# A change to a kernel

A Trainium2 kernel in raw Bass. Each change is traced through the code before it is run; then its result is given, and at the end why.

## The inputs

From the reference program:

~~~python
kernel_name = 'mk_flamingo_gated_d2_seqx_r8_1cd242'
~~~

The reference program's inputs, by name, type and shape:

~~~text
x: float32 [32, 128, 128]
ctx_1024: float32 [32, 77, 128]
g_xattn: float32 [2]
g_ffn: float32 [2]
L0_xattn_wq: float32 [128, 1024]
L0_xattn_wk: float32 [128, 1024]
L0_xattn_wv: float32 [128, 1024]
L0_xattn_wo: float32 [1024, 128]
L0_xattn_bo: float32 [128]
L0_xattn_w1: float32 [128, 512]
L0_xattn_b1: float32 [512]
L0_xattn_w2: float32 [512, 128]
L0_xattn_b2: float32 [128]
L0_xattn_ln1_g: float32 [128]
L0_xattn_ln1_b: float32 [128]
L0_xattn_ln2_g: float32 [128]
L0_xattn_ln2_b: float32 [128]
L0_ffn_gate_w: float32 [64, 128]
L0_ffn_gate_bias: float32 [64]
L0_ffn_Wg: float32 [64, 88, 128]
L0_ffn_Wu: float32 [64, 88, 128]
L0_ffn_Wd: float32 [64, 128, 88]
L0_ffn_Sg: float32 [176, 128]
L0_ffn_Su: float32 [176, 128]
L0_ffn_Sd: float32 [128, 176]
L1_xattn_Wq: float32 [32, 128]
L1_xattn_bq: float32 [32]
L1_xattn_Wk: float32 [32, 128]
L1_xattn_bk: float32 [32]
L1_xattn_Wv: float32 [128, 128]
L1_xattn_bv: float32 [128]
L1_ffn_scale: float32 [128]
L1_ffn_gate_w: float32 [16, 128]
L1_ffn_gate_b: float32 [16]
L1_ffn_mlp1_w: float32 [16, 256, 128]
L1_ffn_mlp1_b: float32 [16, 256]
L1_ffn_mlp2_w: float32 [16, 128, 128]
L1_ffn_mlp2_b: float32 [16, 128]
~~~

## The kernel

This version passes the check below. Parts that the changes do not touch are left out, as marked.

~~~python
import math
from contextlib import ExitStack
import numpy as np
import concourse.bass as bass
from concourse import mybir
F32 = mybir.dt.float32
BF16 = mybir.dt.bfloat16
I32 = mybir.dt.int32
U32 = mybir.dt.uint32
ALU = mybir.AluOpType
ACT = mybir.ActivationFunctionType
AX_X = mybir.AxisListType.X
# ... lines 13 to 23 left out
CHUNKS = 2
TC = B // CHUNKS
G = 4
GC = TC // G
# ... lines 28 to 36 left out
class Steps:
# ... lines 38 to 47 left out
    def loop(self, lo, hi, body, per):
        start = self.base + self.k
        with self.eng.Fori(lo, hi) as i:
            self.base, self.k = (i - lo) * per + start, 0
            body(i)
            assert self.k == per, self.k
        self.base, self.k = start + (hi - lo) * per, 0
def build(nc, a):
    one = lambda i: bass.ds(i, 1)
    ctx = ExitStack()
    with ctx:
# ... lines 59 to 92 left out
        TE = sb("TE", [P, CHUNKS, 2], I32)
        TER = sb("TER", [1, CHUNKS * SLOTS], I32)
# ... lines 95 to 156 left out
        xs = [nc.dram_tensor(f"sorted_rows{c}", [SLOTS * P, D], F32).ap() for c in range(CHUNKS)]
        ys = [nc.dram_tensor(f"sorted_out{c}", [SLOTS * P, D], F32).ap() for c in range(CHUNKS)]
        te_d = nc.dram_tensor("slot_experts", [CHUNKS, SLOTS], I32).ap()
# ... lines 160 to 162 left out
        ld_x = [sem(f"ld_tokens{i}") for i in range(CHUNKS)]
# ... lines 164 to 440 left out
        def layer2_pe(pe):
# ... lines 442 to 526 left out
            pe.wait_ge(e_hte, CHUNKS * SS)
            pe.wait_ge(e_ye, CHUNKS * SS)
# ... lines 529 to 564 left out
        def _(sp):
# ... lines 566 to 576 left out
            for c in range(1, CHUNKS):
                lo, hi = chunk_tiles(c)
                sp.dma_start(X[:, lo:hi, :], a["x"][:, lo:hi, :]).then_inc(ld_x[c], 16)
                sp.dma_start(CTX[:, lo:hi, :], a["ctx"][:, lo:hi, :]).then_inc(ld_x[c], 16)
# ... lines 581 to 586 left out
            for c in range(CHUNKS):
# ... lines 588 to 594 left out
            for c in range(CHUNKS):
# ... lines 596 to 614 left out
                for q in range(SS // 4 - 1):
                    four(q)
                    if c == 0:
                        if q == 2:
                            sp.wait_ge(t_rw, CHUNKS)
# ... lines 620 to 640 left out
        def _(pool):
# ... lines 642 to 650 left out
            def scatter(c):
                pool.wait_ge(t_rw, c + 1)
                pool.wait_ge(zeroed, 16 * CHUNKS)
# ... lines 654 to 667 left out
            def gather(c):
                lo, hi = chunk_tiles(c)
                for i in range(2):
                    pool.wait_ge(e_st[i], 16 * (SS // 2) * (c + 1))
                for b in range(lo, hi):
# ... lines 673 to 680 left out
            for c in range(CHUNKS):
                shared(c)
                scatter(c)
            for c in range(CHUNKS):
                gather(c)
        @block.scalar
        def _(act):
# ... lines 688 to 693 left out
            def attention(c):
                lo, hi = chunk_tiles(c)
# ... lines 696 to 725 left out
                with act.Fori(lo, hi - 1) as b:
# ... lines 727 to 735 left out
                out2(a_qt, a_qte, QT, hi - 1)
                out2(a_p, a_pe, PB, hi - 1)
                g_out(hi - 1, 0)
                g_out(hi - 1, 1)
            def mlp(c):
                lo, hi = c * GC, (c + 1) * GC
# ... lines 742 to 752 left out
                with act.Fori(lo, hi - 1) as g:
# ... lines 754 to 805 left out
            def experts(c):
# ... lines 807 to 817 left out
                def y_out(i, u, first=False):
                    act.wait_ge(e_y, o + i + 1)
                    if not first:
# ... lines 821 to 829 left out
                def body(i, r, first=False):
                    x_out(i + 2)
                    silu(i + 1, (r + 1) % 2)
                    hT_out(i, r % 2)
                    y_out(i - 1, (r - 1) % 2, first)
                body(1, 1, c == 0)
                body(2, 2, c == 0)
                with act.Fori(0, (SS - 8) // 4) as q:
                    for r in range(4):
                        body(q * 4 + (3 + r), 3 + r)
                i = 3 + (SS - 8)
                while i + 2 < SS:
                    body(i, i % 4)
# ... lines 843 to 849 left out
            for c in range(CHUNKS):
# ... lines 851 to 853 left out
            for c in range(CHUNKS):
# ... lines 855 to 857 left out
        def _(dve):
# ... lines 859 to 883 left out
                S.done(v.tensor_tensor(mean, f(1), f(4), ALU.add))
                S.done(v.tensor_tensor(t[:, 0], f(1), f(4), ALU.subtract))
                S.step(v.tensor_tensor(w[:, 1], f(2), f(5), ALU.add))
                S.done(v.tensor_scalar(mean, mean, 0.5, None, ALU.mult))
                S.step(v.scalar_tensor_tensor(t[:, 0], t[:, 0], 0.25, t[:, 0], ALU.mult, ALU.mult))
                S.step(v.scalar_tensor_tensor(w[:, 1], w[:, 1], 1.0 / D, t[:, 0], ALU.mult, ALU.add))
                S.step(v.tensor_scalar(w[:, 0], w[:, 1], EPS, None, ALU.add))
                if twice:
                    S.step(v.scalar_tensor_tensor(w[:, 1], w[:, 0], EPS, w[:, 1], ALU.mult, ALU.add))
                guess(inv[:, 0:n], w[:, 0:n], t[:, 0:n])
                if part is None:
                    newton(inv[:, 0:n], w[:, 0:n], t[:, 0:n])
            def bn(src, dst, places):
                v.memset(PAUSE[:], 0.0)
                for i, j in zip(*places):
                    ins = v.bn_stats(dst[:, i, :], src[:, j, :])
                S.done(ins)
            mean, rstd = ST[:, 0, :], ST[:, 1, :]
            k = slice(0, NC_CTX)
            def tile_stats(tiles, rms=False, part=None):
                S.wait()
                norms(BS[:, tiles, :], mean[:, tiles], ST[:, 1:3, tiles], ST[:, 3:7, tiles], rms, part)
            def input_stats(b, i):
                v.bn_stats(BSX[:, 0, i, :], X[:, b, :])
                return v.bn_stats(BSX[k, 1, i, :], CTX[:, b, :])
            def stats_of(tiles):
                for t in range(tiles.start, tiles.stop):
                    ins = input_stats(t, t)
                S.done(ins)
            def attention_stats(tiles):
                S.wait()
                norms(BSX[:, :, tiles, :], STX[:, 0, :, tiles], STX[:, 1:3, :, tiles], STW[:, :, :, tiles], True)
            def attention(c):
                lo, hi = chunk_tiles(c)
                meanx, rstdx, bothx = (STX[:, i, 0, :] for i in range(3))
                meanc, rstdc = (STX[k, i, 1, :] for i in range(2))
                def z(b):
                    i = b - lo
                    v.tensor_scalar(ZT[:, 0:D], X[:, b, :], meanx[:, one(i)], bothx[:, one(i)], ALU.subtract, ALU.mult)
                    v.tensor_scalar(ZC, CTX[:, b, :], meanc[:, one(i)], rstdc[:, one(i)],
                                    ALU.subtract, ALU.mult).then_inc(a_z, 1)
                def next_z(b):
                    dve.wait_ge(a_t, b)
                    z(b)
                def next_stats(b):
                    S.done(input_stats(b + TC, b - lo))
                def residual(b):
                    i = b - lo
                    S.step(v.tensor_scalar(Y[:, b, :], X[:, b, :], meanx[:, one(i)], rstdx[:, one(i)],
                                           ALU.subtract, ALU.mult))
                    S.done(v.tensor_tensor(Y[:, b, :], Y[:, b, :], ROWS[:, R_BO:R_BO + D], ALU.add))
                def vn(b):
                    i = b - lo
                    S.step(v.tensor_scalar(VN, CTX[:, b, :], meanc[:, one(i)], rstdc[:, one(i)],
                                           ALU.subtract, ALU.mult))
                    S.step(v.tensor_tensor(VN, VN, ROWS[k, R_LN1G:R_LN1G + D], ALU.mult))
                    v.tensor_tensor(VN, VN, ROWS[k, R_LN1B:R_LN1B + D], ALU.add).then_inc(a_vn, 1)
                def normalise(b, j, n, squares, src, dst, done):
                    h = slice(j * H, (j + 1) * H)
                    dve.wait_ge(a_sq, b * 2 + (1 + j))
                    v.tensor_reduce(N2[0:n, h], squares.rearrange("p (h d) -> p h d", h=H), AX_X,
                                    ALU.add).then_inc(a_n2, 1)
                    dve.wait_ge(a_rt, b * 2 + (1 + j))
                    S.step(v.tensor_scalar(RN[0:n, h], RN[0:n, h], 1e-12, None, ALU.max))
                    S.step(v.reciprocal(RN[0:n, h], RN[0:n, h]))
                    v.tensor_tensor(dst.rearrange("p (h d) -> p h d", h=H), src.rearrange("p (h d) -> p h d", h=H),
                                    RN[0:n, h].unsqueeze(2).to_broadcast([n, H, DH]), ALU.mult).then_inc(done, 1)
                def queries(b):
                    normalise(b, 0, P, SQQ, bank(1, 2), QN, a_qn)
                def keys(b):
                    normalise(b, 1, NC_CTX, SQK[k, :], bank(3, 2, 0, NC_CTX), KN[k, :], a_kn)
                def y(b):
                    dve.wait_ge(a_o, b + 1)
                    v.tensor_tensor(Y[:, b, :], bank(7)[:, 0:D], Y[:, b, :], ALU.add).then_inc(a_y, 1)
                    dve.wait_ge(a_y, b + 2)
                    bn(Y, BS, ([b - lo], [b]))
                z(lo)
                if c == 0:
                    dve.wait_ge(ld_x[0], 32)
                    stats_of(slice(G, TC))
# ... lines 964 to 976 stand in the diff
                def body(b, last=False):
                    if not last:
                        next_z(b + 2)
                    if c + 1 < CHUNKS:
                        next_stats(b)
                    residual(b)
                    queries(b + 1)
                    dve.wait_ge(a_p, b + 1)
                    vn(b + 1)
                    keys(b + 1)
                    if last:
                        residual(b + 1)
                        tile_stats(slice(0, TC - 2))
# ... lines 990 to 996 stand in the diff
                y(hi - 1)
            def mlp(c):
                lo, hi = c * GC, (c + 1) * GC
                def z(g):
                    for t in range(G):
                        i = (g - lo) * G + t
                        ins = v.tensor_scalar(ZT[:, t * D:(t + 1) * D], Y[:, g * G + t, :], mean[:, one(i)],
                                              rstd[:, one(i)], ALU.subtract, ALU.mult)
                    ins.then_inc(m_z, 1)
                def x(g):
                    dve.wait_ge(m_o, g + 1)
                    tiles = bass.ds(g * G, G)
                    tmp = TMP.rearrange("p (t d) -> p t d", t=G)
                    S.step(v.tensor_tensor(tmp, bank(5).rearrange("p (t d) -> p t d", t=G), Y[:, tiles, :], ALU.add))
                    S.step(v.tensor_tensor(tmp, tmp, ROWS[:, R_B2:R_B2 + D].unsqueeze(1).to_broadcast([P, G, D]),
                                           ALU.add))
                    v.scalar_tensor_tensor(X[:, tiles, :], tmp, TG[:, 0:1], X[:, tiles, :], ALU.mult,
                                           ALU.add).then_inc(m_x, 1)
                    dve.wait_ge(m_x, g + 2)
                    bn(X, BS, ([(g - lo) * G + t for t in range(G)], [g * G + t for t in range(G)]))
                z(lo)
                dve.wait_ge(m_t, lo + 1)
                z(lo + 1)
                tile_stats(slice(TC - 2, TC))
                if c + 1 < CHUNKS:
                    attention_stats(slice(0, TC))
                def body(g):
                    dve.wait_ge(m_t, g + 2)
                    z(g + 2)
                    x(g)
                S.loop(lo, hi - 2, body, 3)
                x(hi - 2)
                dve.wait_ge(m_z, hi)
                tile_stats(slice(0, TC - G))
                x(hi - 1)
            def route(c):
                lo, hi = c * GC, (c + 1) * GC
                if c:
                    for i in range(2):
                        dve.wait_ge(p_sc[i], 16 * TOPK * (TC // 2) * c)
                else:
                    dve.wait_ge(zeroed, 16 * CHUNKS)
                def z(i):
                    for t in range(i * G, (i + 1) * G):
                        ins = v.tensor_scalar(XR[:, t, :], X[:, c * TC + t, :], mean[:, one(t)],
                                              rstd[:, one(t)], ALU.subtract, ALU.mult)
                    ins.then_inc(r_z, 1)
                z(0)
                z(1)
                z(2)
                tile_stats(slice(TC - G, TC))
                z(3)
                for i in range(GC):
                    choose(c, i)
            def choose(c, i):
                t3 = lambda x: x.rearrange("p (t e) -> p t e", t=G)
                rs, rc, ra = (x[:, 256 * i:256 * (i + 1)] for x in (RS, RC, RA))
                C = t3(rc)
                dve.wait_ge(t_s, c * GC + i + 1)
                S.step(v.tensor_tensor(C, t3(rs), ROWS[:, R_GBIAS:R_GBIAS + E].unsqueeze(1).to_broadcast([P, G, E]),
                                       ALU.add))
                N = G * NG
                c8 = rc.rearrange("p (n w) -> p n w", w=8)
                hi0, lo0 = (RB[:, 128 * k:128 * (k + 1)].rearrange("p (n w) -> p n w", w=4) for k in range(2))
                hi1, lo1, m1 = (RB[:, 256 + 64 * k:320 + 64 * k].rearrange("p (n w) -> p n w", w=2) for k in range(3))
                S.done(v.tensor_tensor(hi0, c8[:, :, 0:4], c8[:, :, 4:8], ALU.max))
                S.step(v.tensor_tensor(lo0, c8[:, :, 0:4], c8[:, :, 4:8], ALU.min))
                S.done(v.tensor_tensor(hi1, hi0[:, :, 0:2], hi0[:, :, 2:4], ALU.max))
                S.done(v.tensor_tensor(m1, hi0[:, :, 0:2], hi0[:, :, 2:4], ALU.min))
                S.step(v.tensor_tensor(lo1, lo0[:, :, 0:2], lo0[:, :, 2:4], ALU.max))
                S.step(v.tensor_tensor(lo1, lo1, m1, ALU.max))
                g12, gout = (RK[:, 48 * k:48 * (k + 1)].rearrange("p (t g) -> p t g", t=G) for k in range(2))
                g8, gl, gm = (RK[:, 96 + 32 * k:128 + 32 * k] for k in range(3))
                pair = lambda x, k: x[:, :, k].rearrange("p (t g) -> p t g", t=G)
                gl3, gm3, g83 = (x.rearrange("p (t g) -> p t g", t=G) for x in (gl, gm, g8))
                S.done(v.memset(g12[:, :, NG:NG + TOPG], GONE))
                S.done(v.tensor_tensor(g12[:, :, 0:NG], pair(hi1, 0), pair(hi1, 1), ALU.max))
                S.done(v.tensor_tensor(gm3, pair(hi1, 0), pair(hi1, 1), ALU.min))
                S.step(v.tensor_tensor(gl3, pair(lo1, 0), pair(lo1, 1), ALU.max))
                S.step(v.tensor_tensor(gl, gl, gm, ALU.max))
# ... lines 1077 to 1105 left out
            def chosen_scores(c):
                sm = RK[:, 512:512 + TC]
                S.step(v.tensor_tensor(t16(RS), t16(RS), SELB[:, :, :], ALU.mult))
                S.step(v.tensor_reduce(sm, t16(RS), AX_X, ALU.add))
                S.step(v.tensor_scalar(sm, sm, 1e-20, None, ALU.add))
                S.step(v.reciprocal(sm, sm))
                S.done(v.tensor_scalar(NSC[:, c * TC:(c + 1) * TC], sm, 2.5, TG[:, 1:2], ALU.mult, ALU.mult))
            nt, end, base = (NT[:, i, :] for i in range(3))
            def slot_counts(c):
                dve.wait_ge(t_rout, (c + 1) * NRK)
                S.wait()
                sh = [P, E, TC]
                big = RS.rearrange("p (e j) -> p e j", e=E)
                S.step(v.tensor_tensor(big, end.unsqueeze(2).to_broadcast(sh),
                                       CON[:, C_STEP:C_STEP + TC].unsqueeze(1).to_broadcast(sh), ALU.is_gt))
                S.done(v.tensor_reduce(nt, big, AX_X, ALU.add))
            def slot_table(c):
                S.wait()
                S.step(v.tensor_tensor_scan(end, NT[:, 3, :], nt, 0.0, ALU.mult, ALU.add))
                S.step(v.tensor_tensor(base, end, nt, ALU.subtract))
                S.done(v.tensor_scalar(base, base, -float(P), BIG, ALU.mult, ALU.add))
                n = SLOTS // 2
                for j in range(2):
                    w = RS[0:n, 64 * j:64 * j + 64]
                    S.done(v.tensor_scalar(w, end[0:n], CON[0:n, C_SLOT + j:C_SLOT + j + 1], None, ALU.is_le))
                S.wait()
                S.step(v.tensor_reduce(NT[0:n, 0, 0:2], RS[0:n, 0:128].rearrange("p (j e) -> p j e", j=2), AX_X, ALU.add))
                v.tensor_scalar(TE[0:n, c, :], NT[0:n, 0, 0:2], E - 1.0, None, ALU.min).then_inc(t_te, 1)
            def positions():
                S.wait()
                S.step(v.tensor_tensor(t16(RA), base.unsqueeze(1).to_broadcast([P, TC, E]), t16(RA), ALU.subtract))
                S.done(v.tensor_tensor(t16(RA), t16(RA), SELB[:, :, :], ALU.mult))
            def eight_positions():
                S.wait()
                for t in range(TC):
                    ins = v.max(t16(RK[:, 0:TC * 8])[:, t, :], t16(RA)[:, t, :])
                S.done(ins)
            def rows_of_positions(c):
                pos = POS[:, c * TC * TOPK:(c + 1) * TC * TOPK]
                slot, r4 = (RS[:, 128 * i:128 * (i + 1)].bitcast(U32) for i in range(2))
                S.wait()
                S.step(v.tensor_scalar(pos, RK[:, 0:TC * 8], -1.0, BIG, ALU.mult, ALU.add))
                S.done(v.tensor_scalar(slot, pos, 7, G - 1, ALU.logical_shift_right, ALU.bitwise_and))
                S.step(v.tensor_scalar(r4, pos, P - 1, 2, ALU.bitwise_and, ALU.logical_shift_left))
                S.step(v.tensor_tensor(slot, slot, r4, ALU.bitwise_or))
                S.step(v.tensor_scalar(pos, pos, 9, 9, ALU.logical_shift_right, ALU.logical_shift_left))
                v.tensor_tensor(pos, pos, slot, ALU.bitwise_or).then_inc(t_rw, 1)
                dve.wait_ge(t_rw, c + 1)
# ... lines 1154 to 1164 left out
            def experts(c):
# ... lines 1166 to 1177 left out
                if not c:
                    last = CHUNKS - 1
                    chosen_scores(last)
                    slot_counts(last)
                    slot_table(last)
                    positions()
                    eight_positions()
                    rows_of_positions(last)
                h(0, 0)
                def body(i, r):
                    h(i + 1, (r + 1) % 4)
                done = 0
                if c:
                    done = 3 * 12
                    dve.wait_ge(r_x, CHUNKS * GC)
                    start = (c - 1) * TC
                    def twelve(q):
                        for r in range(12):
                            body(q * 12 + r, r % 4)
# ... lines 1197 to 1200 left out
                    S.loop(0, 3, twelve, 16 + 3 * 12)
                    b = start + 12
                    for i in range(done, SS - 4):
                        body(i, i % 4)
# ... lines 1205 to 1210 left out
                if done < SS - 4:
                    def four(q):
                        for r in range(4):
                            body(q * 4 + r, r)
                    S.loop(done // 4, SS // 4 - 1, four, 3 * 4)
                if c:
                    body(SS - 4, 0)
                    add_to_x(b, start)
                    body(SS - 3, 1)
                    add_rows(b + 1, (b + 1) % 4)
                    body(SS - 2, 2)
                    add_to_x(b + 1, start)
                    tile_stats(slice(0, TC))
                else:
                    for i in range(SS - 4, SS - 1):
                        body(i, i % 4)
# ... lines 1227 to 1232 left out
            for c in range(CHUNKS):
# ... lines 1234 to 1237 left out
            for c in range(CHUNKS):
# ... lines 1239 to 1241 left out
        def _(pe):
# ... lines 1243 to 1251 left out
            def attention(c):
                lo, hi = chunk_tiles(c)
# ... lines 1254 to 1299 left out
                with pe.Fori(lo, hi - 1) as b:
# ... lines 1301 to 1307 left out
                qT(hi - 1)
                p(hi - 1)
                g(hi - 1)
                o(hi - 1)
# ... lines 1312 to 1316 left out
            def mlp(c):
                lo, hi = c * GC, (c + 1) * GC
# ... lines 1319 to 1332 left out
                with pe.Fori(lo, hi - 1) as g:
# ... lines 1334 to 1336 left out
                down(hi - 1)
            def route(c):
                lo, hi = c * GC, (c + 1) * GC
# ... lines 1340 to 1362 left out
                def down(i):
# ... lines 1364 to 1367 left out
                    else:
                        pe.wait_ge(t_s, hi)
# ... lines 1370 to 1405 left out
            def experts(c):
# ... lines 1407 to 1442 left out
                def body(i, r):
                    gu(i + 1, (r + 1) % 4)
                    T(i + 2, (r + 2) % 4)
                    hT(i)
                    down(i - 1, (r - 1) % 2)
                body(1, 1)
                body(2, 2)
                with pe.Fori(0, (SS - 8) // 4) as q:
                    for r in range(4):
                        body(q * 4 + (3 + r), (3 + r) % 4)
                i = 3 + (SS - 8)
                while i + 2 < SS:
                    body(i, i % 4)
# ... lines 1456 to 1462 left out
            for c in range(CHUNKS):
# ... lines 1464 to 1473 left out
            for c in range(CHUNKS):
# ... lines 1475 to 1537 left out
~~~

## The check

Each version is built for the chip and then run in the instruction-level simulator with its race detector on. The run must end, and the outputs must be finite and agree with the reference within bounds. A version can fail by a data race, a semaphore race, a deadlock, NaN or inf, wrong values, a read of memory that it has not written, or a refusal by the build. The simulator fills memory that was never written with NaN and refuses most reads of bytes that still belong to an earlier tile. The race detector takes semaphore waits and drains, with what follows from them, as order. Queue order serves between TensorE's matmuls and transposes, except in the row-tile case below; on another engine it does not order a compute instruction's write after an earlier compute instruction's read, whatever the distance. It also counts as data races, when nothing orders them, two engines on one PSUM bank and 32-partition quadrant, reads included; two matmuls from different row tiles of one tiling mode into one bank and quadrant; and two Pool instructions in which different Q7 cores both read or both write the same 16 partitions, the cores being counted from each operand's start partition. A wait on an engine's compute instruction covers its earlier compute instructions. Most reads of SBUF or PSUM bytes last written under another tensor's name are refused, padding included.

## Change 1, to the kernel above

~~~diff
--- before.py
+++ after.py
@@ -964,13 +964,6 @@
                     attention_stats(slice(G, TC))
                     dve.wait_ge(ld_rows, 16)
                 vn(lo)
-                if c:
-                    chosen_scores(c - 1)
-                    slot_counts(c - 1)
-                    slot_table(c - 1)
-                    positions()
-                    eight_positions()
-                    rows_of_positions(c - 1)
                 queries(lo)
                 keys(lo)
                 next_z(lo + 1)
@@ -990,7 +983,20 @@
                     y(b)
                 if c + 1 < CHUNKS:
                     dve.wait_ge(ld_x[c + 1], 32)
-                S.loop(lo, hi - 2, body, 10 if c + 1 < CHUNKS else 9)
+                first = lo
+                if c:
+                    body(lo)
+                    slot_counts(c - 1)
+                    slot_table(c - 1)
+                    body(lo + 1)
+                    positions()
+                    body(lo + 2)
+                    eight_positions()
+                    rows_of_positions(c - 1)
+                    body(lo + 3)
+                    chosen_scores(c - 1)
+                    first = lo + 4
+                S.loop(first, hi - 2, body, 10 if c + 1 < CHUNKS else 9)
                 body(hi - 2, True)
                 if c + 1 < CHUNKS:
                     next_stats(hi - 1)
~~~

### Trace

1. Hunks in order.
 - Hunk 1 removes six calls from `attention(c)` for `c` = 1, between `vn(lo)` and `queries(lo)`: `chosen_scores`, `slot_counts`, `slot_table`, `positions`, `eight_positions`, `rows_of_positions`. Among what they touch are RS, RA, SELB, NT, TE, RK, POS, NSC, and the semaphores t_rout, t_te, t_rw.
 - Hunk 2 peels `body(lo)` to `body(lo + 3)` for `c` = 1 and places the calls between them. `chosen_scores(c - 1)` now comes last. The loop starts at `first`.

2. Loop arithmetic. The slices `256 * i` with G = 4 give E = 64. The 128-column `slot` beside `TC * 8` gives TC = 16. For `c` = 1, lo = 16 and hi = 32. Bodies 16 to 19 are peeled, the loop runs 20 to 29, then come `body(30, True)` and `y(31)`. Every tile is visited once. `Steps.loop` takes `start = self.base + self.k` after the peeled steps and uses `(i - lo) * per` with its own lo = 20, so the count continues. `per` stays 9 for `c` = 1. The `one(i)` helper takes Python integers, as in `body(hi - 2, True)`. For `c` = 0, `first = lo` and nothing changes.

3. Does a removed wait matter? The block's waits (`dve.wait_ge(t_rout, (c + 1) * NRK)`, `S.wait()`, `dve.wait_ge(t_rw, c + 1)`) move with it. Could a later t_te or t_rw close a cycle? Pool's `scatter(c)` waits on t_rw, and SP waits for `t_rw` at CHUNKS inside its later loop. The DVE bodies need a_t, a_sq, a_rt, a_p, a_o, which come from PE and ACT in attention. The PE and ACT lines around the start of attention(1) are left out, so no cycle can be shown from print.

4. Data of the moved helpers, in their new order. `slot_counts(0)` reads `end` and writes `nt`. `slot_table(0)` begins with `S.wait()`, reads `nt`, and writes `end`, `base` and TE. `positions` reads `base`, RA and SELB. `eight_positions` reads RA and writes RK. `rows_of_positions` reads RK. The visible peeled bodies write ZT, ZC, Y, VN, N2, RN, QN, KN, BS and PAUSE, which are other names. This chain survives the spreading.

5. `chosen_scores(0)` is the one whose relative order changed. It reads
 `S.step(v.tensor_tensor(t16(RS), t16(RS), SELB[:, :, :], ALU.mult))`,
 then sums into `sm` and writes NSC. It needs the router scores that `choose` reads as `rs` out of RS. Who wrote RS last before it now?
 `slot_counts`: `big = RS.rearrange("p (e j) -> p e j", e=E)` with `sh = [P, E, TC]`, which is 64 × 16 = 1024 columns, all of RS. The `ALU.is_gt` result is 0 or 1. Next, `slot_table` writes comparisons in columns 0:128 of the lower partitions. Then `rows_of_positions` writes integer `slot` and `r4` into columns 0:256. The scores of chunk 0 are gone by the time of the new call. Before the change, `chosen_scores` ran first, so it saw them.

6. Could the scores be refilled in between? Nothing visible on DVE restores them, and the next use of RS for scores belongs to route(1), after attention. SELB is intact but only selects. Lines 1154 to 1164 are left out, yet they follow the overwrite and have no printed source of scores.

7. What numbers result? For tiles 4 to 15, column 64t + e' holds `count[4t + e'//16] > step[e' % 16]`. About 16·128·8 / 64 = 256 rows per expert gives ones at two or three steps in sixteen. A token whose eight chosen columns all miss them is common, roughly a quarter. For tiles 0 to 3 the small integers read as fp32 are subnormals, near 0. Then `sm` = 0 + 1e-20, `v.reciprocal` gives 1e20, and NSC is about 2.5e20 times TG.

8. Where does NSC go? The adding lines are left out, but experts(1) runs `add_to_x(b, start)` for chunk 0 (`start = (c - 1) * TC` = 0) and then `tile_stats(slice(0, TC))`. Values near 1e19 squared and summed over a row exceed 3.4e38, so the variance becomes inf, and the `guess` and `newton` arithmetic makes inf or NaN of it. Were the routed sum or TG very small, the result would instead be finite and wrong.

9. Race check on the new reads: `rows_of_positions` and `chosen_scores` are both DVE, with `S.step` and `S.wait` chains in `body(lo + 3)` between them. The overwrite is ordered, so the failure lies in the data. No operand's engine or memory changed, and there is no growth in space.

10. Weighing: the certain fault on every schedule is RS overwritten before `chosen_scores(0)`. The likely first appearance is overflow to inf or NaN through the 1e20 reciprocal; plain wrong values come second. A hidden cycle on t_te or t_rw is a remote third.

Verdict before the run: it produces NaN or inf (chance of passing: 3 in 100).

### Result

The version produced NaN or inf.

~~~text
NonfiniteError: sb_BS has 984 nonfinite elements, 48.046875%
~~~

## Trying a fix

Step 5 found this fault, and steps 7 and 8 its spread. The percentage implies 2048 elements; P times TC is also 2048, so the 984 likely belong to a one-field read of `BS` in `tile_stats(slice(0, TC))` of `experts(1)`. `chosen_scores(c - 1)` must precede `slot_counts(c - 1)`.

~~~diff
--- before.py
+++ after.py
@@ -987,4 +987,5 @@
                 if c:
                     body(lo)
+                    chosen_scores(c - 1)
                     slot_counts(c - 1)
                     slot_table(c - 1)
@@ -995,5 +996,4 @@
                     rows_of_positions(c - 1)
                     body(lo + 3)
-                    chosen_scores(c - 1)
                     first = lo + 4
                 S.loop(first, hi - 2, body, 10 if c + 1 < CHUNKS else 9)
~~~

`chosen_scores` again reads the scores before anything overwrites RS, and its own `S.step` waits order the overwrite after that read. The helpers stay spread among the peeled bodies. `S` counts the same instructions, and the `vn` steps in `body(lo)` precede the moved reads. The failing run likely reached `experts(1)`, so a deadlock from the later t_te or t_rw is unlikely. A left-out reader or a race hidden behind the bad numbers is the remaining risk. Chance of passing: 92 in 100.

The patched version passed the check.

The run confirms that reading the scores before RS becomes scratch removes the fault; the patched version was not run on a chip. The patch cures it and adds no wait. It gives up only the late place of `chosen_scores(c - 1)`. `body(lo + 3)` stays peeled with no helper after it. Directly before `body(lo)` would likely serve too. The place named for the nonfinite values remains likely, since the run did not test it.

## Why change 1 failed

The deciding rule comes from the code: RS holds chunk 0's router scores until their reader has run, and is scratch afterwards. Before the change, the six calls stood in one block that began with `chosen_scores(c - 1)`, so the reader preceded all three helpers that write RS. DVE follows the same order on a chip, so a chip would compute the same corrupted scales (not run).

The trace in hindsight. The verdict was right, and by the real cause. Step 5 decided it. Step 7's numbers recount: 256 rows per expert, and with 2.5 ones in 16 a miss of all eight is 0.844^8, about 0.26. Together with tiles 0 to 3 that gives about 44% of tokens, near the reported 48%. Step 9 slips in naming an `S.wait` in `body(lo + 3)`, whose printed lines show only `S.step` and `S.done` (`tile_stats`, which has one, runs only with `last`). Step 7's two or three steps rest on unprinted thresholds; step 8's "Values near 1e19" and the path through `add_to_x` rest on left-out lines and a guess about TG. The message settles that doubt in favour of nonfinite values. Step 3's doubt about moved waits is settled for the simulator: the patched version also runs bodies before the t_te and t_rw increments.

To carry over. When calls that share a scratch buffer are reordered, list each call's reads and writes of that buffer and confirm that the last writer before each read is still the intended one; ordered accesses say nothing about whose data is there.
